# A change to a kernel

A Trainium2 kernel in raw Bass. Each change is traced through the code before it is run; then its result is given, and at the end why.

## The inputs

From the reference program:

~~~python
kernel_name = 'mk_xattn_ffn_d1_seqx_r4_2b3bef'
~~~

The reference program's inputs, by name, type and shape:

~~~text
x: float32 [8, 512, 512]
ctx_2048: float32 [8, 1601, 512]
L0_xattn_wq: float32 [512, 512]
L0_xattn_bq: float32 [512]
L0_xattn_wkv: float32 [1024, 512]
L0_xattn_bkv: float32 [1024]
L0_xattn_wp: float32 [512, 512]
L0_xattn_bp: float32 [512]
L0_ffn_w_gate: float32 [512, 8]
L0_ffn_wi_0: float32 [8, 512, 256]
L0_ffn_wi_1: float32 [8, 512, 256]
L0_ffn_wo: float32 [8, 256, 512]
~~~

## The kernel

This version passes the check below. Parts that the changes do not touch are left out, as marked.

~~~python
import itertools
from contextlib import ExitStack, contextmanager
import concourse.bass as bass
from concourse import mybir
F32 = mybir.dt.float32
F16 = mybir.dt.float16
BF16 = mybir.dt.bfloat16
I32 = mybir.dt.int32
U32 = mybir.dt.uint32
ALU = mybir.AluOpType
ACT = mybir.ActivationFunctionType
AX = mybir.AxisListType
P = 128
B, N, C = 8, 512, 512
M = 1601
H, DH = 16, 32
E, TOPK, FF = 8, 2, 256
# ... lines 18 to 24 left out
WSCALE = 64.0
# ... lines 26 to 29 left out
def phase(nc):
    with ExitStack() as held:
        sems = []
        def sem(name):
            sems.append(held.enter_context(nc.semaphore(name)))
            return sems[-1]
        with nc.Block() as block:
            yield block, sem
        for s in sems:
            nc.gpsimd.sem_clear(s)
        nc.all_engine_barrier()
class Steps:
    def __init__(self, eng, sem):
        self.eng, self.sem, self.n = eng, sem, 0
# ... lines 44 to 47 left out
def sbuf(nc, held, name, shape, dt):
    return held.enter_context(nc.sbuf_tensor(name, shape, dt))
def banks(nc, held, names, dt=F32):
    n = 512 if dt == F32 else 1024
    return [held.enter_context(nc.psum_tensor(x, [P, n], dt)) for x in names]
# ... lines 53 to 62 left out
        def _(pool):
            pool.memset(k["ones"][:, :], 1.0).then_inc(filled, 1)
            pool.wait_ge(filled, 1)
            pool.affine_select(out=k["id32"][:, :], in_=k["ones"][:, :], compare_op=ALU.is_equal, fill=0.0,
                               base=0, pattern=[[-1, P]], channel_multiplier=1).then_inc(cut, 1)
        @block.vector
        def _(dve):
            dve.wait_ge(cut, 1)
            dve.tensor_copy(k["id16"][:, :], k["id32"][:, :])
            dve.tensor_copy(k["idb"][:, :], k["id32"][:, :])
    return k
def quantize_weight(nc, k, tag, w, w_t, s_row=None, s_col=None):
    with ExitStack() as held, phase(nc) as (block, sem):
# ... lines 76 to 84 left out
        loaded, step, quantized, spread, turned, rowed = (
            sem(x) for x in ("w_loaded", "w_step", "w_quantized", "w_spread", "w_turned", "w_rowed"))
        @block.sync
        def _(sp):
            sp.dma_start(w_n[:, :, :], w.rearrange("(t p) c -> p t c", p=P)).then_inc(loaded, 16)
# ... lines 90 to 113 left out
        def _(pe):
            pe.wait_ge(spread, 1)
            for t in range(CC):
                last = pe.matmul(ps_s[:, t * P:(t + 1) * P], k["ones"][:, :], diag[:, t, :], start=True, stop=True)
            last.then_inc(rowed, 1)
            pe.wait_ge(quantized, 1)
            for half in range(2):
                for c in range(2 * half, 2 * half + 2):
                    for t in range(CC):
                        at = (c % 2) * C + t * P
                        last = pe.transpose(ps_t[half][:, at:at + P], w_q[:, t, c * P:(c + 1) * P], k["idb"][:, :])
                last.then_inc(turned, 1)
def split_kv_weight(nc, wkv_t, wkv):
    with ExitStack() as held, phase(nc) as (block, sem):
        raw = sbuf(nc, held, "kv_raw", [P, CC, 2 * C], F32)
        loaded, high = sem("kv_loaded"), sem("kv_high")
        @block.sync
        def _(sp):
            for c in range(CC):
                sp.dma_start(raw[:, c, :], wkv_t[c * P:(c + 1) * P, :]).then_inc(loaded, 16)
        @block.vector
        def _(dve):
            dve.wait_ge(loaded, 16 * CC)
            for c in range(CC):
                dve.tensor_scalar(wkv[:, 0, c, :], raw[:, c, :], WSCALE, None, ALU.mult).then_inc(high, 1)
            for c in range(CC):
                dve.wait_ge(high, c + 1)
                dve.scalar_tensor_tensor(out=wkv[:, 1, c, :], in0=raw[:, c, :], scalar=WSCALE,
                                         in1=wkv[:, 0, c, :], op0=ALU.mult, op1=ALU.subtract)
# ... lines 143 to 145 left out
    done(dve.scalar_tensor_tensor(out=tmp, in0=var, scalar=EPS, in1=tmp, op0=ALU.add, op1=ALU.mult))
    done(dve.tensor_scalar(tmp, tmp, -0.5, 1.5, ALU.mult, ALU.add))
    done(dve.tensor_tensor(rstd, rstd, tmp, ALU.mult))
ROUNDS = 4
# ... lines 150 to 165 left out
TT = B * N // P
TILES = 72
# ... lines 168 to 173 left out
    kind, _, r = job
# ... lines 175 to 193 left out
        self.table = {}
# ... lines 195 to 288 left out
def attention_pass(nc, k, t):
    plan = Plan()
    with phase(nc) as (block, sem):
# ... lines 292 to 305 left out
        xn_out = [sem(f"a_xn_out{n}") for n in range(2)]
# ... lines 307 to 320 left out
        def context_low(eng, b, n):
# ... lines 322 to 325 left out
            eng.tensor_tensor(t["ctx"][:, 1, c, a:e], t["ctx_raw"][p % NRAW][:, 0:e - a], t["ctx"][:, 0, c, a:e],
                              ALU.subtract).then_inc(ctx_split, 1)
        @block.sync
        def _(sp):
# ... lines 330 to 353 left out
            for s in range(FIRST, END):
                for b, _ in plan.at("q_load", s):
# ... lines 356 to 358 left out
                    sp.dma_start(t["xm"][:, :, :],
                                 t["x"][b * N:(b + 1) * N, :].rearrange("(t p) c -> p t c", p=P)).then_inc(q_in, 16)
# ... lines 361 to 371 left out
                for b, _ in plan.at("sx_load", s):
# ... lines 373 to 375 left out
                    sp.dma_start(t["sx_row"][:, :],
                                 t["sx"][b * N:(b + 1) * N][None, :].to_broadcast([P, N])).then_inc(sx_in, 16)
                for b, kb in plan.at("q_store", s):
# ... lines 379 to 382 left out
                    sp.dma_start(t["q_full"][kb, :, b * N:(b + 1) * N], t["xm"][:, kb, :]).then_inc(q_out[i % 2], 16)
# ... lines 384 to 388 left out
                for b, m in plan.at("x2_store", s):
                    sp.wait_ge(x2_ready, b * QT + m + 1)
                    sp.dma_start(token_rows(t["x2"], b, m), t["o_full"][b % 2][:, m, :]).then_inc(x2_out[m], 16)
                for b, m in plan.at("xn_store", s):
# ... lines 393 to 399 stand in the diff
        def _(pe):
            def do_scores(s):
                v, j, g = s // SLOTS, s % SLOTS // GROUPS, s % GROUPS
# ... lines 403 to 540 left out
        def _(act):
            def exponentials(s):
# ... lines 543 to 548 left out
                act.activation(t["p"][s % NP][0:r, 0:len(tiles) * N], t["ps_s"][s % 2][0:r, 0:len(tiles) * N],
                               ACT.Exp, scale=float(DH) ** -0.5 / WSCALE).then_inc(shifted, 1)
# ... lines 551 to 573 left out
            def context_high(b, n):
# ... lines 575 to 580 left out
                act.copy(t["ctx"][:, 0, c, a:e], t["ctx_raw"][p % NRAW][:, 0:e - a]).then_inc(ctx_high, 1)
            for s in range(FIRST, END):
# ... lines 583 to 603 left out
                for b, m in plan.at("q_turned", s):
# ... lines 605 to 608 left out
                    act.copy(t["xq_t"][:, :, m * P:(m + 1) * P],
                             bank(job)[:, :].bitcast(BF16)[:, 0:C].rearrange("p (c n) -> p c n", c=CC)).then_inc(freed(job), 1)
# ... lines 611 to 624 left out
                for b, m in plan.at("turned", s):
# ... lines 626 to 630 left out
                    act.copy(t["oq_t"][:, :, :],
                             bank(job)[:, :].bitcast(BF16)[:, 0:C].rearrange("p (c n) -> p c n", c=CC)).then_inc(freed(job), 1)
# ... lines 633 to 637 left out
                for b, m in plan.at("high", s):
                    i = b * QT + m
                    act.wait_ge(centred, i + 1)
                    if i >= 2:
                        act.wait_ge(xn_out[i % 2], 16 * (i // 2))
# ... lines 643 to 645 left out
                for b, m in plan.at("xn_copy", s):
# ... lines 647 to 649 left out
                    if i >= 2:
                        wait_matmuls(act, ("gate", (i - 2) // QT, (i - 2) % QT))
                    act.copy(t["xn_t"][i % 2][:, :, :, :].rearrange("p s c n -> p (s c n)"),
                             bank(job)[:, :].bitcast(F16)).then_inc(freed(job), 1)
        @block.vector
        def _(dve):
            done = Steps(dve, dve_step)
            def low_probabilities(s):
# ... lines 658 to 662 left out
                high = full.bitcast(BF16).rearrange("p (n two) -> p n two", two=2)[:, :, 1]
# ... lines 664 to 775 left out
                    dve.scalar_tensor_tensor(out=t["xn_parts"][i % 2][:, 1, :], in0=t["o_full"][b % 2][:, m, :],
                                             scalar=t["rstd"][:, m:m + 1], in1=t["xn_parts"][i % 2][:, 0, :],
                                             op0=ALU.mult, op1=ALU.subtract).then_inc(xn_low, 1)
# ... lines 779 to 847 left out
        sb = lambda name, shape, dt=F32: sbuf(nc, held, "a_" + name, shape, dt)
# ... lines 849 to 861 left out
        t["xn_parts"] = [sb(f"xn_parts{n}", [P, 2, C], F16) for n in range(2)]
# ... lines 863 to 874 left out
def judge_range(nc, k, t):
    with ExitStack() as held, phase(nc) as (block, sem):
        sb = lambda name, shape: sbuf(nc, held, "j_" + name, shape, F32)
# ... lines 878 to 898 left out
        def _(pe):
            pe.wait_ge(ready, 1)
            pe.matmul(ps[0:1, 0:1], fit[:, :], k["ones"][:, 0:1], start=True, stop=True).then_inc(summed, 1)
def attention_with_maximum(nc, k, t):
    ROUNDS = [range(0, 8), range(8, KT)]
    with ExitStack() as held:
        sb = lambda name, shape: sbuf(nc, held, "g_" + name, shape, F32)
# ... lines 906 to 920 left out
        with nc.Fori(0, B) as b, nc.Fori(0, NBLK) as kb, phase(nc) as (block, sem):
# ... lines 922 to 929 left out
            def _(sp):
                sp.dma_start(ctx[:, :, :], t["ctx_t"][bass.ds(b, 1), :, :].rearrange("a (c p) n -> p (a c) n", p=P)).then_inc(loaded, 16)
                for n in range(2):
                    sp.dma_start(w[:, n, :, :], t["wkv_t"][:, bass.ds(kb * P + n * C, P)].rearrange("(c p) f -> p c f", p=P)).then_inc(loaded, 16)
                with nc.allow_non_contiguous_dma(reason="one bias for each partition"):
                    sp.dma_start(bk[:, :], t["bkv"][bass.ds(kb * P, P)].rearrange("(p a) -> p a", a=1)).then_inc(loaded, 16)
                sp.dma_start(bv[:, :], t["bkv"][bass.ds(kb * P + C, P)][None, :].to_broadcast([P, P])).then_inc(loaded, 16)
                with nc.allow_non_contiguous_dma(reason="one bias for each partition"):
                    sp.dma_start(bq[:, :], t["bq_in"][bass.ds(kb * P, P)].rearrange("(p a) -> p a", a=1)).then_inc(loaded, 16)
                sp.dma_start(q_t[:, :], t["q_full"][bass.ds(kb, 1), :, bass.ds(b * N, N)].rearrange("a p n -> (a p) n")).then_inc(loaded, 16)
                sp.wait_ge(biased, 1)
                sp.dma_start(t["o"][bass.ds(b * N, N), bass.ds(kb * P, P)].rearrange("(t p) c -> p t c", p=P), out[:, :, :]).then_inc(stored, 16)
                sp.wait_ge(stored, 16)
# ... lines 943 to 985 left out
            def _(act):
                for i in range(len(STEPS)):
                    act.wait_ge(topped, i + 1)
                    if i > 0:
                        act.wait_ge(turned, 2 * i)
                        act.wait_ge(normed, i)
                    act.activation(prob[:, :], ps_s[:, 0:M], ACT.Exp, bias=top[:, 0:1], scale=scale,
                                   accum_out=total[:, 0:1]).then_inc(raised, 1)
# ... lines 994 to 1031 left out
def project_outputs(nc, k, t):
    with ExitStack() as held:
        sb = lambda name, shape, dt=F32: sbuf(nc, held, "u_" + name, shape, dt)
        o, xin, x2 = ([sb(f"{x}{n}", [P, QT, C]) for n in range(2)] for x in ("o", "xin", "x2"))
        oy, y, xn = sb("oy", [P, QT, C]), sb("y", [P, QT, C]), sb("xn", [P, QT, C])
        oq = [sb(f"oq{n}", [P, QT, C], BF16) for n in range(2)]
        oqt = sb("oqt", [P, CC, N], BF16)
        parts = [sb(f"parts{n}", [P, QT, 2, C], F16) for n in range(2)]
# ... lines 1040 to 1048 left out
        with nc.Fori(0, B // ROUNDS) as i, phase(nc) as (block, sem):
# ... lines 1050 to 1054 left out
            o_in, x_in, x2_out, xn_out = (
                [sem(f"u_{x}{n}") for n in range(2)] for x in ("o_in", "x_in", "x2_out", "xn_out"))
            @block.sync
            def _(sp):
                rows = lambda a, n: a[bass.ds(i * (ROUNDS * N) + n * N, N), :].rearrange("(t p) c -> p t c", p=P)
                def load(n):
# ... lines 1061 to 1063 left out
                    sp.dma_start(o[n % 2][:, :, :], rows(t["o"], n)).then_inc(o_in[n % 2], 16)
                    sp.dma_start(xin[n % 2][:, :, :], rows(t["x"], n)).then_inc(x_in[n % 2], 16)
                load(0)
                load(1)
                for n in range(ROUNDS):
                    sp.wait_ge(x2_ready, QT * (n + 1))
                    sp.dma_start(rows(t["x2"], n), x2[n % 2][:, :, :]).then_inc(x2_out[n % 2], 16)
                    if n + 2 < ROUNDS:
# ... lines 1072 to 1078 stand in the diff
            @block.gpsimd
            def _(pool):
                def add_bias(n):
                    pool.wait_ge(x_in[n % 2], 16 * (n // 2 + 1))
                    pool.tensor_tensor(xin[n % 2][:, :, :], xin[n % 2][:, :, :],
                                       t["bp_row"][:, None, :].to_broadcast([P, QT, C]), ALU.add).then_inc(biased, 1)
                add_bias(0)
                for n in range(ROUNDS):
# ... lines 1087 to 1096 left out
                    pool.wait_ge(high, n + 1)
                    pool.tensor_tensor(parts[n % 2][:, :, 1, :], xn[:, :, :], parts[n % 2][:, :, 0, :],
                                       ALU.subtract).then_inc(split, 1)
            @block.scalar
            def _(act):
# ... lines 1102 to 1107 left out
                for n in range(ROUNDS):
# ... lines 1109 to 1113 left out
                    if n >= 1:
                        act.wait_ge(split, n)
# ... lines 1116 to 1120 left out
                    if n >= 2:
                        act.wait_ge(xn_out[n % 2], 16 * (n // 2))
                    act.copy(parts[n % 2][:, :, 0, :], xn[:, :, :]).then_inc(high, 1)
                    for g in range(4):
                        act.wait_ge(xn_turned, 4 * n + g + 1)
                        if n >= 1 and g == 0:
                            act.wait_ge(gated, n)
# ... lines 1128 to 1130 left out
            def _(dve):
                done = Steps(dve, step)
                def quantize(n):
# ... lines 1134 to 1143 left out
                    dve.tensor_scalar(oq[n % 2][:, :, :], o[n % 2][:, :, :], ROUND, None, ALU.subtract).then_inc(quantized, 1)
                def read_logits(n):
                    dve.wait_ge(gated, n + 1)
# ... lines 1147 to 1177 left out
            def _(pe):
# ... lines 1179 to 1198 left out
                for n in range(ROUNDS):
                    if n + 1 < ROUNDS:
                        project(n + 1)
                    for g in range(4):
                        if g == 0:
                            pe.wait_ge(high, n + 1)
                        if g == 2:
                            pe.wait_ge(split, n + 1)
# ... lines 1207 to 1217 left out
                    for m in range(QT):
                        for part in range(2):
                            for c in range(CC):
                                last = pe.matmul(ps_g[:, m * 2 * E:(m + 1) * 2 * E],
                                                 parts_t[:, part, c, m * P:(m + 1) * P], t["gate"][:, c, :],
# ... lines 1223 to 1228 stand in the diff
        raw = [sbuf(nc, held, f"e_raw{n}", [P, 2, 2 * FF], F32) for n in range(PIECES)]
        loaded = [sem(f"e_loaded{n}") for n in range(PIECES)]
        high, split = sem("e_high"), sem("e_split")
        def weight_piece(e, n, part):
            return t["wi"][:, e, part, 2 * n:2 * n + 2, :] if n < 2 else t["wo"][:, e, part, :, :]
        sb = lambda name, shape, dt=F32: sbuf(nc, held, "r_" + name, shape, dt)
        best = sb("best", [P, TT, 8])
        index = sb("index", [P, TT, 8], U32)
        chosen = sb("chosen", [P, TOPK, TT])
# ... lines 1238 to 1242 left out
        gap, ratio, first = (sb(n, [P, TT]) for n in ("gap", "ratio", "first"))
        pos, where_f, where, within_f, within = (
            sb("pos", [P, TOPK, TT]), sb("where_f", [P, TOPK, TT]), sb("where", [P, TOPK, TT], F16),
            sb("within_f", [P, TOPK, TT]), sb("within", [P, TOPK, TT], F16))
        w_high = sb("w_high", [P, TOPK, TT], F16)
        w_low = sb("w_low", [P, TOPK, TT], F16)
# ... lines 1249 to 1260 stand in the diff
        tile_i = sb("tile_i", [1, TILES], I32)
        tile_f = sb("tile_f", [1, TILES])
        passed = sb("passed", [1, TILES, E])
        of_tile = sb("of_tile", [1, TILES])
        before = sb("before", [P, P])
        before_b = sb("before_b", [P, P], BF16)
        ones_b = sb("ones_b", [P, P], BF16)
        ps_before, ps_total, ps_table = banks(nc, held, ["r_pb", "r_pt", "r_ps"])
        made, spread, step, hot_ready, summed, gap_ready, ratio_ready, tile_ready, listed = (
            sem("r_" + n) for n in ("made", "spread", "step", "hot_ready", "summed", "gap_ready", "ratio_ready",
                                    "tile_ready", "listed"))
        marked = [sem(f"r_marked{c}") for c in range(TOPK)]
        @block.gpsimd
        def _(pool):
            pool.iota(experts_i[:, :], [[1, E]], base=0, channel_multiplier=0)
            pool.iota(tile_i[:, :], [[1, TILES]], base=0, channel_multiplier=0)
            pool.iota(lane_i[:, :, :], [[1, P]], base=0, channel_multiplier=0)
            pool.iota(number_i[:, :, :], [[1, TILES]], base=0, channel_multiplier=0)
            pool.iota(block_i[:, :], [[1, TT]], base=0, channel_multiplier=0)
            pool.iota(row_i[:, :], [[1, 1]], base=1, channel_multiplier=1)
            pool.affine_select(out=before[:, :], in_=k["ones"][:, :], compare_op=ALU.is_gt, fill=0.0, base=0,
                               pattern=[[1, P]], channel_multiplier=-1).then_inc(made, 1)
        @block.sync
        def _(sp):
            for e in range(E):
                for n in range(PIECES):
                    if e >= 1:
                        sp.wait_ge(split, PIECES * (e - 1) + n + 1)
                    for h in range(2):
                        if n < 2:
                            sp.dma_start(raw[n][:, :, h * FF:(h + 1) * FF],
                                         (t["wi_0"], t["wi_1"])[h][e, n * 2 * P:(n + 1) * 2 * P, :]
                                         .rearrange("(c p) f -> p c f", p=P)).then_inc(loaded[n], 16)
                        else:
                            sp.dma_start(raw[n][:, h, :], t["w_out"][e, h * P:(h + 1) * P, :]).then_inc(loaded[n], 16)
        @block.scalar
        def _(act):
            def high_pieces(experts):
                for e in experts:
                    for n in range(PIECES):
# ... lines 1301 to 1314 stand in the diff
        def _(pe):
            pe.wait_ge(hot_ready, 1)
            flat = any_hot_b[:, :, :].rearrange("p t e -> p (t e)")
            pe.matmul(ps_before[:, 0:TT * E], before_b[:, :], flat, start=True, stop=True)
            pe.matmul(ps_total[:, 0:TT * E], ones_b[:, :], flat, start=True, stop=True).then_inc(summed, 1)
# ... lines 1320 to 1326 stand in the diff
        @block.vector
        def _(dve):
            done = Steps(dve, step)
            pieces = iter([(e, n) for e in range(E) for n in range(PIECES)])
            def low_pieces(count):
                flat = lambda a: a.rearrange("p a b -> p (a b)")
                for e, n in itertools.islice(pieces, count):
                    dve.wait_ge(high, PIECES * e + n + 1)
                    dve.scalar_tensor_tensor(out=flat(weight_piece(e, n, 1)), in0=flat(raw[n][:, :, :]),
                                             scalar=WSCALE, in1=flat(weight_piece(e, n, 0)), op0=ALU.mult,
                                             op1=ALU.subtract).then_inc(split, 1)
# ... lines 1338 to 1343 left out
            dve.tensor_tensor(gap[:, :], best[:, :, 1], best[:, :, 0], ALU.subtract).then_inc(gap_ready, 1)
# ... lines 1345 to 1379 left out
            done(dve.tensor_tensor(starts[:, :], e_src[:, :], tiles[:, :], ALU.subtract))
            done(dve.tensor_scalar(base[:, :], starts[:, :], float(P), None, ALU.mult))
            done(dve.tensor_tensor(place[:, :, :], src[:, :, :], total[:, :, :], ALU.subtract))
            done(dve.tensor_tensor(place[:, :, :], place[:, :, :], base[:, None, :].to_broadcast([P, TT, E]), ALU.add))
            done(dve.tensor_tensor(flat(place), flat(place), ps_before[:, 0:TT * E], ALU.add))
            low_pieces(2)
            for c in range(TOPK):
# ... lines 1387 to 1393 stand in the diff
            dve.tensor_copy(where[:, :, :], where_f[:, :, :])
            done(dve.scalar_tensor_tensor(out=within_f[:, :, :], in0=where_f[:, :, :], scalar=float(-P), in1=pos[:, :, :],
                                          op0=ALU.mult, op1=ALU.add))
            dve.tensor_copy(within[:, :, :], within_f[:, :, :])
            dve.wait_ge(ratio_ready, 1)
            done(dve.tensor_scalar(first[:, :], ratio[:, :], 1.0, None, ALU.add))
            done(dve.reciprocal(first[:, :], first[:, :]))
            dve.tensor_copy(t["weights"][:, 0, :], first[:, :])
            done(dve.tensor_tensor(t["weights"][:, 1, :], ratio[:, :], first[:, :], ALU.mult))
# ... lines 1403 to 1420 stand in the diff
            done(dve.tensor_reduce(of_tile[:, :], passed[:, :, :], AX.X, ALU.add))
            done(dve.tensor_scalar(of_tile[:, :], of_tile[:, :], -1.0, None, ALU.add))
# ... lines 1423 to 1429 stand in the diff
                                          op0=ALU.mult, op1=ALU.add))
# ... lines 1431 to 1456 stand in the diff
        @block.gpsimd
# ... lines 1458 to 1474 stand in the diff
                sp.wait_ge(y_out[n], 16 * (TILES // NY))
        @block.tensor
        def _(pe):
            def turn_x(n):
# ... lines 1479 to 1486 stand in the diff
                pe.wait_ge(x_copied, n + 1)
                if n >= 2:
                    pe.wait_ge(multiplied, n - 1)
                for m in range(TERMS * CC):
                    c, term = m // TERMS, m % TERMS
                    x_part, w_part = (0, 1, 0)[term], (0, 0, 1)[term]
                    last = pe.matmul(ps_h[n % 2][:, :], xt[n % 2][:, x_part, c, :],
                                     t["wi"][:, bass.ds(e, 1), w_part, c, :].rearrange("p a f -> p (a f)"),
                                     start=(m == 0), stop=(m == TERMS * CC - 1))
                last.then_inc(hidden, 1)
            def turn_inner(n):
                pe.wait_ge(split, n + 1)
# ... lines 1499 to 1506 left out
            def produce(n, e):
                pe.wait_ge(i_copied, n + 1)
                if n >= 2:
                    pe.wait_ge(y_ready, n - 1)
# ... lines 1511 to 1519 left out
            for n in range(TILES + 2):
# ... lines 1521 to 1525 left out
                if n + 1 < TILES:
# ... lines 1527 to 1529 left out
        @block.scalar
        def _(act):
            def finish(n):
# ... lines 1533 to 1538 stand in the diff
                act.wait_ge(hidden, n + 1)
                act.activation(gate[n % 2][:, :], ps_h[n % 2][:, 0:FF], ACT.Silu, scale=1.0 / WSCALE).then_inc(gated, 1)
                act.wait_ge(multiplied, n + 1)
                act.copy(parts[n % 2][:, 0, :], inner[n % 2][:, :]).then_inc(high, 1)
                if n >= 2:
                    finish(n - 2)
            finish(TILES - 2)
            finish(TILES - 1)
        @block.vector
        def _(dve):
            def copy_x(n):
                dve.wait_ge(x_turned, n + 1)
                if n >= 2:
                    dve.wait_ge(hidden, n - 1)
                dve.tensor_copy(xt[n % 2][:, :, :, :].rearrange("p s c n -> p (s c n)"), ps_x[n % 2][:, :]).then_inc(x_copied, 1)
            def copy_inner(n):
                dve.wait_ge(i_turned, n + 1)
                if n >= 2:
# ... lines 1557 to 1612 stand in the diff
    t = {"x": x, "out": out, "ctx_t": ctx_t, "wkv_t": wkv_t, "bkv": bkv, "bq_in": bq, "wi_0": wi_0, "wi_1": wi_1,
         "w_out": w_out}
    for name, shape, dt in (
        ("q_full", (NBLK, P, B * N), F32),
# ... lines 1617 to 1634 stand in the diff
            t["wp_t"] = sbuf(nc, outputs, "wp_t", [P, CC, C], BF16)
            t["o_inv"] = sbuf(nc, outputs, "o_inv", [P, UNITS, HB, QT], F32)
            t["moments"] = sbuf(nc, outputs, "moments", [P, TT, 2], F32)
            with ExitStack() as early:
                t["wkv"] = sbuf(nc, early, "wkv", [P, 2, CC, 2 * C], F16)
                t["wq_t"] = sbuf(nc, early, "wq_t", [P, CC, C], BF16)
                t["bk"], t["bv_row"] = sbuf(nc, early, "bk", [P, NBLK], F32), sbuf(nc, early, "bv_row", [P, C], F32)
                t["sq"], t["bq"] = (sbuf(nc, early, n, [P, NBLK], F32) for n in ("sq", "bq"))
                with ExitStack() as first, phase(nc) as (block, sem):
                    gate_raw = sbuf(nc, first, "gate_raw", [P, CC, E], F32)
                    rows_in, high = sem("rows_in"), sem("gate_high")
                    @block.sync
                    def _(sp):
                        sp.dma_start(t["bp_row"][:, :], bp[None, :].to_broadcast([P, C])).then_inc(rows_in, 16)
                        sp.dma_start(t["bv_row"][:, :], bkv[C:2 * C][None, :].to_broadcast([P, C])).then_inc(rows_in, 16)
                        sp.dma_start(gate_raw[:, :, :], w_gate.rearrange("(c p) e -> p c e", p=P)).then_inc(rows_in, 16)
                        with nc.allow_non_contiguous_dma(reason="one bias for each partition"):
                            sp.dma_start(t["bk"][:, :], bkv[0:C].rearrange("(k p) -> p k", p=P)).then_inc(rows_in, 16)
                            sp.dma_start(t["bq"][:, :], bq.rearrange("(k p) -> p k", p=P)).then_inc(rows_in, 16)
                        sp.wait_ge(rows_in, 80)
                    @block.vector
                    def _(dve):
                        dve.memset(k["eps"][:, :], EPS)
                        dve.wait_ge(rows_in, 80)
                        dve.tensor_scalar(t["bk"][:, :], t["bk"][:, :], WSCALE, None, ALU.mult)
                        dve.tensor_scalar(t["gate"][:, :, 0:E], gate_raw[:, :, :], WSCALE, None, ALU.mult).then_inc(high, 1)
                        dve.wait_ge(high, 1)
                        dve.scalar_tensor_tensor(out=t["gate"][:, :, E:2 * E], in0=gate_raw[:, :, :], scalar=WSCALE,
                                                 in1=t["gate"][:, :, 0:E], op0=ALU.mult, op1=ALU.subtract)
# ... lines 1664 to 1667 left out
            judge_range(nc, k, t)
            unfit = nc.values_load(t["unfit"][0:1, 0:1], min_val=0, max_val=1)
            with nc.If(unfit > 0):
                attention_with_maximum(nc, k, t)
# ... lines 1672 to 1684 stand in the diff
    from concourse import mybir as _mybir
    from concourse.bass_utils import run_bass_kernel_spmd as _run
    nc = _bacc.Bacc("TRN2", target_bir_lowering=False, num_devices=1)
    order = [("x", (0, 1, 2)), ("ctx_2048", (0, 2, 1)), ("L0_xattn_wq", (0, 1)), ("L0_xattn_bq", (0,)),
# ... lines 1689 to 1700 left out
~~~

## The check

Each version is built for the chip and then run in the instruction-level simulator with its race detector on. The run must end, and the outputs must be finite and agree with the reference within bounds. A version can fail by a data race, a semaphore race, a deadlock, NaN or inf, wrong values, a read of memory that it has not written, or a refusal by the build. The simulator fills memory that was never written with NaN and refuses most reads of bytes that still belong to an earlier tile.

## Change 1, to the kernel above

~~~diff
--- before.py
+++ after.py
@@ -393,7 +393,7 @@
                     i = b * QT + m
                     sp.wait_ge(xn_low, i + 1)
                     sp.dma_start(token_rows(t["xn"], b, m),
-                                 t["xn_parts"][i % 2][:, :, :].rearrange("p s c -> p (s c)")).then_inc(xn_out[i % 2], 16)
+                                 t["xn_parts"][i % 2][:, :, :].rearrange("p s c -> p (s c)").bitcast(F32)).then_inc(xn_out[i % 2], 16)
             for n in range(2):
                 sp.wait_ge(xn_out[n], 16 * B * QT // 2)
         @block.tensor
@@ -1072,7 +1072,7 @@
                         load(n + 2)
                     sp.wait_ge(split, n + 1)
                     sp.dma_start(rows(t["xn"], n),
-                                 parts[n % 2][:, :, :, :].rearrange("p t s c -> p t (s c)")).then_inc(xn_out[n % 2], 16)
+                                 parts[n % 2][:, :, :, :].rearrange("p t s c -> p t (s c)").bitcast(F32)).then_inc(xn_out[n % 2], 16)
                 for n in range(2):
                     sp.wait_ge(x2_out[n], 16 * ROUNDS // 2)
                     sp.wait_ge(xn_out[n], 16 * ROUNDS // 2)
@@ -1223,6 +1223,8 @@
                                                  start=(part == 0 and c == 0), stop=(part == 1 and c == CC - 1))
                     last.then_inc(gated, 1)
 PIECES = 3
+VALUES = 6
+NOWHERE = 1 << 20
 MB = FF // P
 def route(nc, k, t):
     with ExitStack() as held, phase(nc) as (block, sem):
@@ -1249,12 +1251,17 @@
         block_i, block_f = sb("block_i", [P, TT], I32), sb("block_f", [P, TT], F16)
         row_i, row_1 = sb("row_i", [P, 1], I32), sb("row_1", [P, 1])
         spare = sb("spare", [P, 1])
-        lane_i, lane = sb("lane_i", [P, P, 1], I32), sb("lane", [P, P, TT], F16)
-        number_i, number = sb("number_i", [P, TILES, 1], I32), sb("number", [P, TILES, TT], F16)
+        lane_i, number_i = sb("lane_i", [P, P, 1], I32), sb("number_i", [P, TILES, 1], I32)
         lane_hot = [sb(f"lane_hot{c}", [P, P, TT], F16) for c in range(TOPK)]
-        tile_hot = [sb(f"tile_hot{c}", [P, TILES, TT], F16) for c in range(TOPK)]
-        marks = [sb(f"marks{c}", [P, 4, TILES, TT], F16) for c in range(TOPK)]
-        table = sb("table", [P, 4, TILES])
+        marks = [sb(f"marks{c}", [P, VALUES, TILES, TT], F16) for c in range(TOPK)]
+        tile_hot = [marks[c][:, VALUES - 1, :, :] for c in range(TOPK)]
+        number = marks[1][:, 2, :, :]
+        lane = marks[1][:, 0:2, :, :].rearrange("p v q n -> p (v q n)")[:, 0:P * TT].rearrange("p (l n) -> p l n", n=TT)
+        second, tile_1, other_tile, other_lane = (
+            sb("second", [P, TOPK, TT]), sb("tile_1", [P, TOPK, TT]), sb("other_tile", [P, TOPK, TT], F16),
+            sb("other_lane", [P, TOPK, TT], F16))
+        partner = sb("partner", [P, TILES])
+        table = sb("table", [P, VALUES, TILES])
         empty, token = sb("empty", [P, TILES]), sb("token", [P, TILES])
         experts_i = sb("experts_i", [P, E], I32)
         experts = sb("experts", [P, E])
@@ -1301,14 +1308,14 @@
                         act.wait_ge(loaded[n], 32 * (e + 1))
                         act.mul(weight_piece(e, n, 0), raw[n][:, :, :], WSCALE).then_inc(high, 1)
             act.wait_ge(made, 1)
-            act.copy(lane[:, :, :], lane_i[:, :, :].to_broadcast([P, P, TT]))
-            act.copy(number[:, :, :], number_i[:, :, :].to_broadcast([P, TILES, TT])).then_inc(spread, 1)
+            act.copy(lane, lane_i[:, :, :].to_broadcast([P, P, TT]))
+            act.copy(number, number_i[:, :, :].to_broadcast([P, TILES, TT])).then_inc(spread, 1)
             act.wait_ge(gap_ready, 1)
             act.activation(ratio[:, :], gap[:, :], ACT.Exp, scale=1.0 / WSCALE).then_inc(ratio_ready, 1)
             high_pieces(range(0, 4))
             for c in range(TOPK):
-                act.wait_ge(tile_ready, c + 1)
-                act.activation(marks[c][:, 0, :, :], tile_hot[c][:, :, :], ACT.Identity,
+                act.wait_ge(tile_ready, TOPK)
+                act.activation(marks[c][:, 0, :, :], tile_hot[c], ACT.Identity,
                                scale=row_1[:, 0:1]).then_inc(marked[c], 1)
                 high_pieces(range(4 + 2 * c, 6 + 2 * c))
         @block.tensor
@@ -1320,7 +1327,7 @@
             for c in range(TOPK):
                 pe.wait_ge(marked[c], 2)
                 for n in range(TT):
-                    last = pe.matmul(ps_table[:, 0:4 * TILES], lane_hot[c][:, :, n],
+                    last = pe.matmul(ps_table[:, 0:VALUES * TILES], lane_hot[c][:, :, n],
                                      marks[c][:, :, :, n].rearrange("p v q -> p (v q)"),
                                      start=(c == 0 and n == 0), stop=(c == TOPK - 1 and n == TT - 1))
             last.then_inc(listed, 1)
@@ -1387,7 +1394,6 @@
                 last = dve.tensor_tensor(hot[:, c, :, :], hot[:, c, :, :], place[:, :, :], ALU.mult)
             done(last)
             done(dve.tensor_reduce(pos[:, :, :], hot[:, :, :, :], AX.X, ALU.add))
-            dve.tensor_copy(t["rows"][:, :, :], pos[:, :, :])
             done(dve.tensor_scalar(where_f[:, :, :], pos[:, :, :], 1.0 / P, -0.5 + 0.5 / P, ALU.mult, ALU.add))
             done(dve.tensor_scalar(where_f[:, :, :], where_f[:, :, :], ROUND, None, ALU.add))
             done(dve.tensor_scalar(where_f[:, :, :], where_f[:, :, :], ROUND, None, ALU.subtract))
@@ -1403,18 +1409,31 @@
             done(dve.tensor_copy(w_high[:, :, :], t["weights"][:, :, :]))
             done(dve.tensor_tensor(w_low[:, :, :], t["weights"][:, :, :], w_high[:, :, :], ALU.subtract))
             low_pieces(2)
+            done(dve.tensor_tensor(second[:, 1, :], pos[:, 1, :], pos[:, 0, :], ALU.is_gt))
+            dve.tensor_scalar(second[:, 0, :], second[:, 1, :], -1.0, 1.0, ALU.mult, ALU.add)
+            done(dve.tensor_scalar(tile_1[:, :, :], where_f[:, :, :], 1.0, None, ALU.add))
+            for c in range(TOPK):
+                dve.tensor_tensor(other_tile[:, c, :], tile_1[:, 1 - c, :], second[:, c, :], ALU.mult)
+                last = dve.tensor_tensor(other_lane[:, c, :], within_f[:, 1 - c, :], second[:, c, :], ALU.mult)
+            done(last)
             dve.wait_ge(spread, 1)
             for c in range(TOPK):
+                dve.tensor_tensor(lane_hot[c][:, :, :], lane, within[:, c, None, :].to_broadcast([P, P, TT]), ALU.is_equal)
+            for c in range(TOPK):
+                dve.tensor_tensor(tile_hot[c], number, where[:, c, None, :].to_broadcast([P, TILES, TT]),
+                                  ALU.is_equal).then_inc(tile_ready, 1)
+            dve.wait_ge(tile_ready, TOPK)
+            low_pieces(1)
+            for c in range(TOPK):
                 over = lambda a: a[:, c, None, :].to_broadcast([P, TILES, TT])
-                dve.tensor_tensor(tile_hot[c][:, :, :], number[:, :, :], over(where), ALU.is_equal).then_inc(tile_ready, 1)
-                dve.wait_ge(tile_ready, c + 1)
-                dve.tensor_tensor(lane_hot[c][:, :, :], lane[:, :, :],
-                                  within[:, c, None, :].to_broadcast([P, P, TT]), ALU.is_equal)
-                dve.tensor_tensor(marks[c][:, 1, :, :], tile_hot[c][:, :, :],
+                dve.tensor_tensor(marks[c][:, 1, :, :], tile_hot[c],
                                   block_f[:, None, :].to_broadcast([P, TILES, TT]), ALU.mult)
+                dve.tensor_tensor(marks[c][:, 2, :, :], tile_hot[c], over(w_high), ALU.mult)
                 low_pieces(2)
-                dve.tensor_tensor(marks[c][:, 2, :, :], tile_hot[c][:, :, :], over(w_high), ALU.mult)
-                dve.tensor_tensor(marks[c][:, 3, :, :], tile_hot[c][:, :, :], over(w_low), ALU.mult).then_inc(marked[c], 1)
+                dve.tensor_tensor(marks[c][:, 3, :, :], tile_hot[c], over(w_low), ALU.mult)
+                dve.tensor_tensor(marks[c][:, 4, :, :], tile_hot[c], over(other_tile), ALU.mult)
+                dve.wait_ge(marked[c], 1)
+                dve.tensor_tensor(tile_hot[c], tile_hot[c], over(other_lane), ALU.mult).then_inc(marked[c], 1)
                 low_pieces(2)
             done(dve.tensor_tensor(passed[:, :, :], tile_f[:, :, None].to_broadcast([1, TILES, E]),
                                    starts[0:1, None, :].to_broadcast([1, TILES, E]), ALU.is_ge))
@@ -1423,7 +1442,7 @@
             dve.tensor_copy(t["expert_of"][:, :], of_tile[:, :])
             low_pieces(3)
             dve.wait_ge(listed, 1)
-            done(dve.tensor_copy(table[:, :, :].rearrange("p v q -> p (v q)"), ps_table[:, 0:4 * TILES]))
+            done(dve.tensor_copy(table[:, :, :].rearrange("p v q -> p (v q)"), ps_table[:, 0:VALUES * TILES]))
             dve.tensor_tensor(t["slot_weight"][:, :], table[:, 2, :], table[:, 3, :], ALU.add)
             dve.tensor_scalar(empty[:, :], table[:, 0, :], 0.0, None, ALU.is_equal)
             done(dve.scalar_tensor_tensor(out=token[:, :], in0=table[:, 1, :], scalar=float(P), in1=table[:, 0, :],
@@ -1431,26 +1450,43 @@
             done(dve.tensor_scalar(empty[:, :], empty[:, :], spare[:, 0:1], None, ALU.mult))
             done(dve.tensor_tensor(token[:, :], token[:, :], empty[:, :], ALU.add))
             dve.tensor_scalar(t["slots"][:, :], token[:, :], -1.0, None, ALU.add)
+            done(dve.tensor_scalar(empty[:, :], table[:, 4, :], 0.5, float(NOWHERE), ALU.is_lt, ALU.mult))
+            done(dve.scalar_tensor_tensor(out=partner[:, :], in0=table[:, 4, :], scalar=float(P), in1=table[:, 5, :],
+                                          op0=ALU.mult, op1=ALU.add))
+            done(dve.scalar_tensor_tensor(out=partner[:, :], in0=partner[:, :], scalar=float(-P), in1=empty[:, :],
+                                          op0=ALU.add, op1=ALU.max))
+            dve.tensor_copy(t["partners"][:, :], partner[:, :])
+            dve.scalar_tensor_tensor(out=t["targets"][:, :], in0=token[:, :], scalar=-1.0, in1=empty[:, :],
+                                     op0=ALU.add, op1=ALU.max)
             done(dve.tensor_scalar(t["slot_weight"][:, :], t["slot_weight"][:, :], 1.0 / WSCALE, None, ALU.mult))
             low_pieces(E * PIECES)
-NX = 4
+NX = 6
 NY = 4
+NZ = 5
+NR = 3
+BEHIND = 6
+ADDED = 4
 def run_experts(nc, k, t):
     with ExitStack() as held, phase(nc) as (block, sem):
         sb = lambda name, shape, dt: sbuf(nc, held, "f_" + name, shape, dt)
-        xs = [sb(f"xs{n}", [P, 2 * C], F16) for n in range(NX)]
+        xs = [sb(f"xs{n}", [P, 2 * C], F32) for n in range(NX)]
         xt = [sb(f"xt{n}", [P, 2, CC, P], F16) for n in range(2)]
         gate = [sb(f"gate{n}", [P, FF], F32) for n in range(2)]
         inner = [sb(f"inner{n}", [P, FF], F32) for n in range(2)]
         parts = [sb(f"parts{n}", [P, 2, FF], F16) for n in range(2)]
         it = [sb(f"it{n}", [P, 2, MB, P], F16) for n in range(2)]
         y = [sb(f"y{n}", [P, C], F32) for n in range(NY)]
+        z = [sb(f"z{n}", [P, C], F32) for n in range(NZ)]
+        other = [sb(f"other{n}", [P, C], F32) for n in range(NR)]
         ps_x = banks(nc, held, ["f_px0", "f_px1"], F16)
         ps_h = banks(nc, held, ["f_ph0", "f_ph1"])
         ps_i = banks(nc, held, ["f_pi0", "f_pi1"], F16)
         ps_y = banks(nc, held, ["f_py0", "f_py1"])
         x_in = [sem(f"f_x_in{n}") for n in range(NX)]
         y_out = [sem(f"f_y_out{n}") for n in range(NY)]
+        z_out = [sem(f"f_z_out{n}") for n in range(NZ)]
+        other_in = [sem(f"f_other_in{n}") for n in range(NR)]
+        cleared, begun, added = sem("f_cleared"), sem("f_begun"), sem("f_added")
         x_turned, x_copied, hidden, gated, multiplied, high, split, i_turned, i_copied, produced, y_ready = (
             sem("f_" + n) for n in ("x_turned", "x_copied", "hidden", "gated", "multiplied", "high", "split",
                                     "i_turned", "i_copied", "produced", "y_ready"))
@@ -1458,17 +1494,38 @@
         def _(pool):
             def gather(n):
                 if n >= NX:
-                    pool.wait_ge(x_turned, n - NX + 1)
+                    pool.wait_ge(begun, n - NX + 1)
                 pool.indirect_dma_start(
-                    out=xs[n % NX][:, :], out_offset=None, in_=t["xn"][:, :],
+                    out=xs[n % NX][:, :], out_offset=None, in_=t["xr"][:, :],
                     in_offset=bass.IndirectOffsetOnAxis(ap=t["slots"][:, n:n + 1], axis=0)).then_inc(x_in[n % NX], 16)
-            for n in range(TILES):
-                gather(n)
+            def gather_other(n):
+                if n == 1:
+                    pool.wait_ge(cleared, 1)
+                if n >= NR:
+                    pool.wait_ge(added, n - NR + 1)
+                pool.wait_ge(y_out[(n - 1) % NY], 16 * ((n - 1) // NY + 1))
+                pool.indirect_dma_start(
+                    out=other[n % NR][:, :], out_offset=None, in_=t["ys"][0:n * P, :],
+                    in_offset=bass.IndirectOffsetOnAxis(ap=t["partners"][:, n:n + 1], axis=0),
+                    bounds_check=n * P - 1, oob_is_err=False).then_inc(other_in[n % NR], 16)
+            def scatter(n):
+                pool.wait_ge(added, n + 1)
+                pool.indirect_dma_start(
+                    out=t["out"][:, :], out_offset=bass.IndirectOffsetOnAxis(ap=t["targets"][:, n:n + 1], axis=0),
+                    in_=z[n % NZ][:, :], in_offset=None,
+                    bounds_check=B * N - 1, oob_is_err=False).then_inc(z_out[n % NZ], 16)
+            for n in range(TILES + BEHIND + 3):
+                if n < TILES:
+                    gather(n)
+                if BEHIND < n < TILES + BEHIND:
+                    gather_other(n - BEHIND)
+                if n >= BEHIND + 3:
+                    scatter(n - BEHIND - 3)
+            for n in range(NZ):
+                pool.wait_ge(z_out[n], 16 * len(range(n, TILES, NZ)))
         @block.sync
         def _(sp):
             for n in range(TILES):
-                if n % 2 == 1 and n // 2 < TT:
-                    sp.dma_start(t["res"][:, n // 2, :], t["x2"][n // 2 * P:(n // 2 + 1) * P, :]).then_inc(t["res_in"], 16)
                 sp.wait_ge(y_ready, n + 1)
                 sp.dma_start(t["ys"][n * P:(n + 1) * P, :], y[n % NY][:, :]).then_inc(y_out[n % NY], 16)
             for n in range(NY):
@@ -1479,8 +1536,9 @@
                 pe.wait_ge(x_in[n % NX], 16 * (n // NX + 1))
                 if n >= 2:
                     pe.wait_ge(x_copied, n - 1)
+                parts_x = xs[n % NX][:, 0:C].bitcast(F16)
                 for b in range(2 * CC):
-                    last = pe.transpose(ps_x[n % 2][:, b * P:(b + 1) * P], xs[n % NX][:, b * P:(b + 1) * P],
+                    last = pe.transpose(ps_x[n % 2][:, b * P:(b + 1) * P], parts_x[:, b * P:(b + 1) * P],
                                         k["id16"][:, :])
                 last.then_inc(x_turned, 1)
             def hide(n, e):
@@ -1533,6 +1591,7 @@
                 act.wait_ge(produced, n + 1)
                 if n >= NY:
                     act.wait_ge(y_out[n % NY], 16 * (n // NY))
+                    act.wait_ge(begun, n - NY + 1)
                 act.activation(y[n % NY][:, :], ps_y[n % 2][:, :], ACT.Copy,
                                scale=t["slot_weight"][:, n:n + 1]).then_inc(y_ready, 1)
             for n in range(TILES):
@@ -1557,56 +1616,38 @@
                     dve.wait_ge(produced, n - 1)
                 dve.tensor_copy(it[n % 2][:, :, :, :].rearrange("p s m n -> p (s m n)"),
                                 ps_i[n % 2][:, 0:2 * MB * P]).then_inc(i_copied, 1)
+            def begin_sum(n):
+                dve.wait_ge(y_ready, n + 1)
+                if n >= NZ:
+                    dve.wait_ge(z_out[n % NZ], 16 * (n // NZ))
+                dve.scalar_tensor_tensor(out=z[n % NZ][:, :], in0=y[n % NY][:, :], scalar=t["slot_weight"][:, n:n + 1],
+                                         in1=xs[n % NX][:, C:2 * C], op0=ALU.mult,
+                                         op1=ALU.add).then_inc(begun, 1)
+            def add_other(n):
+                if n >= 1:
+                    dve.wait_ge(other_in[n % NR], 16 * ((n - 1) // NR + 1))
+                dve.tensor_tensor(z[n % NZ][:, :], z[n % NZ][:, :], other[n % NR][:, :], ALU.add).then_inc(added, 1)
+            for n in range(NR):
+                last = dve.memset(other[n][:, :], 0.0)
+            last.then_inc(cleared, 1)
             copy_x(0)
-            for n in range(TILES):
-                if n >= 1:
+            for n in range(TILES + ADDED):
+                if 1 <= n <= TILES:
                     copy_inner(n - 1)
                 if n + 1 < TILES:
                     copy_x(n + 1)
-                dve.wait_ge(gated, n + 1)
-                dve.scalar_tensor_tensor(out=inner[n % 2][:, :], in0=ps_h[n % 2][:, FF:2 * FF],
-                                         scalar=1.0 / WSCALE, in1=gate[n % 2][:, :], op0=ALU.mult,
-                                         op1=ALU.mult).then_inc(multiplied, 1)
-                dve.wait_ge(high, n + 1)
-                dve.tensor_tensor(parts[n % 2][:, 1, :], inner[n % 2][:, :], parts[n % 2][:, 0, :],
-                                  ALU.subtract).then_inc(split, 1)
-            copy_inner(TILES - 1)
-def combine(nc, t):
-    with ExitStack() as held, phase(nc) as (block, sem):
-        NB = 4
-        rows = [sbuf(nc, held, f"c_rows{n}", [P, TOPK, C], F32) for n in range(NB)]
-        res = t["res"]
-        y_in = [sem(f"c_y_in{n}") for n in range(NB)]
-        out = sem("c_out")
-        first, second = sem("c_first"), sem("c_second")
-        @block.gpsimd
-        def _(pool):
-            for n in range(TT):
-                if n >= NB:
-                    pool.wait_ge(second, n - NB + 1)
-                for c in range(TOPK):
-                    pool.indirect_dma_start(
-                        out=rows[n % NB][:, c, :], out_offset=None, in_=t["ys"][:, :],
-                        in_offset=bass.IndirectOffsetOnAxis(ap=t["rows"][:, c, n:n + 1], axis=0)).then_inc(y_in[n % NB], 16)
-        @block.vector
-        def _(dve):
-            for n in range(TT):
-                if n == 0:
-                    dve.wait_ge(t["res_in"], 16 * TT)
-                dve.wait_ge(y_in[n % NB], 16 * TOPK * (n // NB + 1))
-                dve.scalar_tensor_tensor(out=res[:, n, :], in0=rows[n % NB][:, 0, :],
-                                         scalar=1.0, in1=res[:, n, :],
-                                         op0=ALU.mult, op1=ALU.add).then_inc(first, 1)
-                dve.wait_ge(first, n + 1)
-                dve.scalar_tensor_tensor(out=res[:, n, :], in0=rows[n % NB][:, 1, :],
-                                         scalar=1.0, in1=res[:, n, :],
-                                         op0=ALU.mult, op1=ALU.add).then_inc(second, 1)
-        @block.scalar
-        def _(act):
-            for n in range(TT):
-                act.wait_ge(second, n + 1)
-                act.dma_start(t["out"][n * P:(n + 1) * P, :], res[:, n, :]).then_inc(out, 16)
-            act.wait_ge(out, 16 * TT)
+                if n < TILES:
+                    dve.wait_ge(gated, n + 1)
+                    dve.scalar_tensor_tensor(out=inner[n % 2][:, :], in0=ps_h[n % 2][:, FF:2 * FF],
+                                             scalar=1.0 / WSCALE, in1=gate[n % 2][:, :], op0=ALU.mult,
+                                             op1=ALU.mult).then_inc(multiplied, 1)
+                    dve.wait_ge(high, n + 1)
+                    dve.tensor_tensor(parts[n % 2][:, 1, :], inner[n % 2][:, :], parts[n % 2][:, 0, :],
+                                      ALU.subtract).then_inc(split, 1)
+                if 2 <= n < TILES + 2:
+                    begin_sum(n - 2)
+                if n >= ADDED:
+                    add_other(n - ADDED)
 def program(nc, x, ctx_t, wq, bq, wkv_t, bkv, wp, bp, w_gate, wi_0, wi_1, w_out, out):
     x = x.rearrange("b n c -> (b n) c")
     out = out.rearrange("b n c -> (b n) c")
@@ -1617,18 +1658,18 @@
         ("q_t", (2, NBLK, P, B * N), F16),
         ("sx", (B * N,), F32),
         ("o", (B * N, C), F32),
-        ("x2", (B * N, C), F32),
-        ("xn", (B * N, 2 * C), F16),
+        ("xr", (B * N, 2 * C), F32),
         ("ys", (TILES * P, C), F32),
     ):
         t[name] = nc.dram_tensor("d_" + name, shape, dt).ap()
+    t["xn"], t["x2"] = t["xr"][:, 0:C], t["xr"][:, C:2 * C]
     with ExitStack() as held:
         sb = lambda name, shape, dt=F32: sbuf(nc, held, name, shape, dt)
         k = make_constants(nc, held)
         k["eps"] = sb("eps", [P, 1])
         t["unfit"] = sb("unfit", [1, 1], I32)
         t["gate"], t["logits"] = sb("gate", [P, CC, 2 * E], F16), sb("logits", [P, TT, E])
-        t["rows"], t["weights"] = sb("rows", [P, TOPK, TT], U32), sb("weights", [P, TOPK, TT])
+        t["weights"] = sb("weights", [P, TOPK, TT])
         t["expert_of"] = sb("expert_of", [1, TILES], I32)
         with ExitStack() as outputs:
             t["bp_row"], t["sp_row"] = (sbuf(nc, outputs, n, [P, C], F32) for n in ("bp_row", "sp_row"))
@@ -1672,13 +1713,10 @@
                 project_outputs(nc, k, t)
         t["wi"] = sb("wi_parts", [P, E, 2, CC, 2 * FF], F16)
         t["wo"] = sb("wo_parts", [P, E, 2, MB, C], F16)
-        t["slots"] = sb("slots", [P, TILES], U32)
+        t["slots"], t["partners"], t["targets"] = (sb(n, [P, TILES], U32) for n in ("slots", "partners", "targets"))
         t["slot_weight"] = sb("slot_weight", [P, TILES])
         route(nc, k, t)
-        t["res"] = sb("res", [P, TT, C])
-        t["res_in"] = held.enter_context(nc.semaphore("res_in"))
         run_experts(nc, k, t)
-        combine(nc, t)
 def kernel(**inputs):
     import numpy as _np
     import concourse.bacc as _bacc
~~~

### Trace

1. The diff, hunk by hunk.
 - `xn` stores in `attention_pass` and `project_outputs`: F16 source bitcast to F32.
 - New constants `VALUES`, `NOWHERE`.
 - `route` buffers: `lane`, `number` and `tile_hot` become views of `marks`; `second`, `tile_1`, `other_tile`, `other_lane`, `partner` are new; `table` grows.
 - `route` ACT: both marks wait `tile_ready` at `TOPK`.
 - `route` PE: `ps_table` width is `VALUES * TILES`.
 - `route` DVE: `rows` dropped; partner values built; new wait on `marked[c]`; one more `low_pieces(1)`; `partners` and `targets` written.
 - `run_experts`: `xs` F32 of 2C; rings `z` and `other`; semaphores `z_out`, `other_in`, `cleared`, `begun`, `added`; pool gathers, reads partners and scatters; SP loses the `res` loads; ACT waits `begun`; DVE gains `begin_sum` and `add_other`.
 - `combine` and `res` removed; DRAM `xn` and `x2` become halves of `xr`.

2. Bitcast and `xr`. `parts` viewed as `p t (s c)` has 1024 F16 contiguous, so 512 F32, which matches `t["xr"][:, 0:C]`. Could a pair of F16 values look like an F32 NaN? The upper F16 would need exponent 31, which no finite F16 has. The gather reads 1024 F32 per row into `xs`; `parts_x = xs[n % NX][:, 0:C].bitcast(F16)` gives 1024 F16, and eight transposes of 128 use them all. `xs[:, C:2*C]` is the x2 row. Closed.

3. Views in `marks`. `marks[1][:, 0:2]` holds 2·72·32 = 4608 elements, and `lane` needs 128·32 = 4096. `number` is value 2 of `marks[1]`. Who overwrites them first? ACT writes `marks[1][:, 0]` after `act.wait_ge(tile_ready, TOPK)`. On DVE both `lane_hot` reads precede both `tile_hot` writes, whose increments make 2, and VectorE is a strict FIFO, as the Trainium skill's PSUM page states. DVE's own overwrites follow `dve.wait_ge(tile_ready, TOPK)`. Value 5 is multiplied in place only after `dve.wait_ge(marked[c], 1)`, so ACT's read of it has ended. PE waits `marked[c]` at 2, which needs both increments. 6·72 = 432 F32 fit one 512-wide bank. Closed.

4. Does the new wait on `marked[c]` deadlock with the weight pieces? ACT runs `high_pieces(range(0, 4))` before mark 0; expert 3's last load needs `split` at 9. Mark 1 comes after expert 5, whose last load needs 15. Let L be the low pieces issued before the marks loop: mark 0 needs L + 2 ≥ 9, mark 1 needs L + 6 ≥ 15, so L ≥ 9. Printed are 2 + 2 + 1 = 5; the other calls lie in left-out lines 1338 to 1379. The count cannot be completed. An upper check: before `tile_ready` at 2 the pieces must not exceed 12, and the old code had four more before its second `tile_ready`. No failure shown, none excluded.

5. Partner numbers. `second[:, 1]` is 1 where pos 1 is greater; `second[:, 0]` is its complement. `other_tile` is the partner tile + 1 for the later slot, else 0. Table value 4 below 0.5 makes `empty` = 2^20. For a later slot, `partner` = (tile+1)·128 + lane − 128, its exact row in `ys`. `targets` = max(token − 1, `empty`), so only later slots have a legal target; 2^20 exceeds both bounds. Tile numbers up to 72 and lanes up to 127 are exact in F16. `empty` is overwritten after `done` of its reader. Closed.

6. Is the partner row written? The two experts of a token differ and `base` is a multiple of P, so the partner lies in an earlier tile, inside `ys[0:n*P]`. `gather_other(n)` waits for tile n−1's `y_out`; the earlier calls on the same queue waited for tiles 0 to n−2. Rows skipped by the bound keep old data in `other`: zeros by the memset (`cleared` waited at n = 1), later finite rows, and their targets are skipped too. `other[0]` is rewritten first by n = 3 after `added` reaches 1. Closed.

7. Space in `run_experts`. `xs` rises from 8 to 24 KiB, `z` adds 10, `other` adds 6; `res` of 64 KiB is gone. Route: `marks` 55296 bytes replaces 36864 + 9216 + 8192 + 4608 = 58880, more than the new small tiles add. Closed.

8. Pool loop for deadlock. At trip 20: `gather(20)` waits `begun` at 15, `begin_sum(14)` in DVE trip 16, which needs `copy_x(17)` and so gather 17, issued. Its `z_out` wait at 14 ≥ 5 needs scatter 9, pool trip 18, issued. `add_other(11)` in DVE trip 15 needs `gather_other(11)`, pool trip 17, issued. `gather_other(14)` waits `added` 12 and tile 13's store; ACT stores 13 in its trip 15. `finish(n)` waits `begun` at n−3, made in DVE trip n−2. The last trips, to 80, issue `gather_other(71)` at 77 and `scatter(71)` at 80. No cycle. The old `x_turned` wait is covered: `begun` n follows `y_ready` n, which follows the transposes.

9. `add_other(n)` reads `z` written two DVE trips earlier by `begin_sum(n)`. In mid-loop, the wait on `high` depends on a later DVE increment of `multiplied`, so the write is complete. At the tail, begin 70 is in trip 72 and add 70 in trip 74; `gather_other(70)` waits `added` 68 and tile 69's store, so no semaphore links them. Three other DVE operations lie between: add 68, begin 71, add 69. The Trainium skill's VectorE page says one intervening DVE operation removes the stale read it measured. Whether the detector asks for more is not shown; a small risk of a race remains.

10. What does `z` hold? ACT writes `y` by `act.activation(y[n % NY][:, :], ps_y[n % 2][:, :], ACT.Copy, scale=t["slot_weight"][:, n:n + 1])`, so `y` = ps_y · w/64 (the end of `route` multiplies `slot_weight` by `1.0 / WSCALE`). The 64 in `wo` cancels it: `y` is already w · expert output. SP stores that `y` to `ys`. `begin_sum` then has `in0=y[n % NY][:, :], scalar=t["slot_weight"][:, n:n + 1]`, op0 mult. Is the weight applied twice? Yes: z = w · expert · w/64 + x2. The old `combine` used `scalar=1.0` for both terms.

11. Does anything undo it? `slot_weight` is the same tile in both lines, with no write between. `add_other` adds the partner row with weight once. The scattered row is x2 + w_a·y_a + (w_b²/64)·y_b, where b is the later slot. With w_b near 0.5, the term is below one hundredth of its proper size. One of the two expert terms is practically lost for every token.

12. Weighing. Certain on every schedule: the double weight of step 10, giving finite values with one expert's share missing. Only possible: a detector complaint at the tail (step 9) and a stall from the unseen piece count (step 4). The forecast is wrong values against the reference.

Verdict before the run: it gives wrong values (chance of passing: 4 in 100).

### Result

The version failed with a data race.

~~~text
RaceCondition: Single-core race (core 0)
READ(f_z0) without proper synchronization with prior op WRITE(f_z0) which is DVE instruction #2365, but this READ is only synchronized with DVE instructions through #2364.
Prior Instruction I-50927 : DVE TensorScalarPtr wait:S[f_z_out0]>=224 out=[dt.float32@f_z0_set:[[512, 128], [1, 512]]] in=[dt.float32@f_y2_set:[[512, 128], [1, 512]], dt.float32@slot_weight_set+70:[[72, 128], [1, 1]], dt.float32@f_xs4_set+512:[[1024, 128], [1, 512]]] op0=AluOpType.mult reverse0=False op1=AluOpType.add reverse1=False apply_transpose=False is_tensor_scalar_addr=False is_scalar_tensor_tensor=True is_tensor_tensor_scan=False negate_second_output=False  update:S[f_begun]++1
Current Instruction I-50936 : DVE TensorTensor wait:S[f_other_in1]>=384 out=[dt.float32@f_z0_set:[[512, 128], [1, 512]]] in=[dt.float32@f_z0_set:[[512, 128], [1, 512]], dt.float32@f_other1_set:[[512, 128], [1, 512]]] op=AluOpType.add  update:S[f_added]++1
~~~

## Trying a fix

Step 9 found this: begin_sum(70), DVE #2365, writes f_z0, and add_other(70) reads it behind f_other_in1>=384, ordered only through #2364. A repair can await begun at n+1. Step 10's double weight is separate and also needs mending: begin_sum takes scalar 1.0.

~~~diff
--- before.py
+++ after.py
@@ -1621,8 +1621,9 @@
                 if n >= NZ:
                     dve.wait_ge(z_out[n % NZ], 16 * (n // NZ))
-                dve.scalar_tensor_tensor(out=z[n % NZ][:, :], in0=y[n % NY][:, :], scalar=t["slot_weight"][:, n:n + 1],
+                dve.scalar_tensor_tensor(out=z[n % NZ][:, :], in0=y[n % NY][:, :], scalar=1.0,
                                          in1=xs[n % NX][:, C:2 * C], op0=ALU.mult,
                                          op1=ALU.add).then_inc(begun, 1)
             def add_other(n):
+                dve.wait_ge(begun, n + 1)
                 if n >= 1:
                     dve.wait_ge(other_in[n % NR], 16 * ((n - 1) // NR + 1))
~~~

Each begin_sum(n) stands two DVE trips before add_other(n), so the new wait cannot block, and it orders tiles 70 and 71 as well as the earlier ones. Later increments of begun follow the counted ones on the same engine. With scalar 1.0, z is x2 plus the once-weighted y, and add_other supplies the partner. The remaining risk is a value or scatter fault in parts the run had not yet compared; it looks small. Chance of passing: 88 in 100.

The patched version passed the check.

The run confirms that both edits together build, finish without a race and agree with the reference; the patched version was not run on a chip. The patch cures the fault. Neither edit was run alone, so the double weight as a failure of its own is not proven by a run. Nothing of the change is given up: `begin_sum(n)` stands two DVE trips before the new wait, which also covers tile 71.

## Why change 1 failed

The rule, from the message, is that queue order alone does not order a DVE read after a DVE write. Before the change, `combine` put `dve.wait_ge(first, n + 1)` between its two sums and used `scalar=1.0`.

The Trainium skill's VectorE page also asks for a semaphore, but measured that one intervening DVE operation removes the stale read; three stand here, so on that measurement only the checker objects.

The trace in hindsight. Step 9 found the pair and that "no semaphore links them". It then weighed the pair by the chip's stale-read measurement and called it "a small risk". The code was already decisive: the check has a race detector, and the `dve` code in `route` and in the removed `combine` puts `done` or an explicit wait between dependent operations. Step 12 wrongly ranked this as only possible; no other semaphore orders the pair at tile 70, and it is met before outputs are compared.

Step 9 also skipped tile 69, which the `high` wait no longer covers. There `begin_sum(71)` waits for `y_ready` at 72, which goes back through `produced` and `i_copied` to `copy_inner(71)`, issued after begin 69. Tile 71 has the same gap as tile 70; the failing run stopped before it.

Steps 10 and 11 hold on the code: the weight is applied to a `y` already scaled. The wrong values were never compared in a run, since the race came first; the patched version drops that factor and passes. Step 4's stall did not occur, since the run reached the tail. In step 8 SP, not ACT, stores `y`.

To carry over. When a software-pipelined loop gains a write and a later read of one buffer on the same VectorE queue, find the wait that orders them, directly or through other engines, in the drain trips too, where the main body's waits are skipped. A missing link fails the race detector even when other operations lie between.
